# A change to a kernel

A Trainium2 kernel in raw Bass. Each change is traced through the code before it is run; then its result is given, and at the end why.

## The inputs

From the reference program:

~~~python
kernel_name = 'mk_gnn_resnorm_d2_gnn_r8_ef6e15'
~~~

The reference program's inputs, by name, type and shape:

~~~text
x: float32 [6250, 128]
src: int32 [206250]
dst: int32 [206250]
edge_type_8: int32 [206250]
edge_weight: float32 [206250]
L0_gnn_rel_emb: float32 [8, 128, 128]
L1_gnn_W_msg: float32 [128, 128]
L1_gnn_b_msg: float32 [128]
L1_gnn_W_att: float32 [256, 1]
L1_gnn_b_att: float32 [1]
L1_gnn_W_ih: float32 [384, 128]
L1_gnn_b_ih: float32 [384]
L1_gnn_W_hh: float32 [384, 128]
L1_gnn_b_hh: float32 [384]
L1_gnn_gamma: float32 [128]
L1_gnn_beta: float32 [128]
~~~

## The kernel

This version passes the check below. Parts that the changes do not touch are left out, as marked.

~~~python
import concourse.bass as bass
from concourse import mybir
from contextlib import ExitStack
F32 = mybir.dt.float32
I32 = mybir.dt.int32
F16 = mybir.dt.float16
U32 = mybir.dt.uint32
ALU = mybir.AluOpType
ACT = mybir.ActivationFunctionType
AX = mybir.AxisListType
P = 128
NODES = 6250
FEAT = 128
# ... lines 14 to 17 left out
GROUP = TILES * P
# ... lines 19 to 22 left out
WINDOW = 58
WINDOWS = -(-NODES // WINDOW)
BLOCKS = -(-NODES // P)
LAST_ROWS = NODES - (BLOCKS - 1) * P
PADDED = BLOCKS * P
SUM_COLS = PADDED + WINDOW
CHUNK = 448
CHUNKS = PADDED // CHUNK
MSG_ROW = FEAT + 1
MSG_ALL = FEAT + 2
PANEL = 8
PANELS = -(-GROUPS // PANEL)
LAST_PANEL = GROUPS - (PANELS - 1) * PANEL
CHUNK_BLOCKS = 7
COUNT_CHUNKS = BLOCKS // CHUNK_BLOCKS
BANK_BLOCKS = 8
BANKS = -(-BLOCKS // BANK_BLOCKS)
BANK_COLS = BANK_BLOCKS * WINDOW
PANEL_COLS = PANEL * WINDOW
# ... lines 42 to 45 left out
WORDS = 6
ROWS_WORD = 4
COUNT_COLS = BLOCKS * WINDOW
NO_MATCH = -1.0
REL_TURN = 8
REL_TURNS = (BLOCKS - 1) // REL_TURN
BASE_TURN = 1
WORDS_TURN = 2
WORD_STORES = 4
# ... lines 55 to 61 stand in the diff
assert TILE_START[-1] + TILE_WINDOW == WINDOW and PANELS % 2 == 0 and COUNT_CHUNKS * CHUNK_BLOCKS == BLOCKS
assert GROUPS % WORD_STORES == 0 and REL_TURNS * REL_TURN + 1 == BLOCKS and ROUNDS * SLOTS == GROUPS and (BLOCKS - 1) % 4 == 0 and CHUNKS * CHUNK == PADDED
def build(nc, x, src, dst, edge_type, edge_weight, rel_emb, w_msg, b_msg, w_att, b_att, w_ih, b_ih,
          w_hh, b_hh, gamma, beta, out):
    ctx = ExitStack()
    with ctx:
        def sb(name, shape, dt=F32):
            return ctx.enter_context(nc.sbuf_tensor(name, shape, dt))
        def sem(name):
            return ctx.enter_context(nc.semaphore(name))
# ... lines 72 to 74 left out
        edge_table = nc.dram_tensor("edge_table", (P, GROUPS * WORDS * TILES), I32, kind="Internal").ap()
# ... lines 76 to 78 left out
        window_iota_i = sb("window_iota_i", [P, WINDOW], I32)
        window_iota = sb("window_iota", [P, WINDOW])
        window_start_i = sb("window_start_i", [P, WINDOWS], I32)
# ... lines 82 to 84 left out
        table_w = sb("table_w", [P, MSG_ALL])
        table_bias = sb("table_bias", [P, MSG_ALL])
# ... lines 87 to 95 left out
        node_space = sb("node_space", [P, PADDED + SUM_COLS])
        nodes_t = node_space[:, 0:PADDED]
        sums_t = node_space[:, PADDED:]
        att_rows = sb("att_rows", [P, SUM_COLS])
        row_space = sb("row_space", [P, BLOCKS * MSG_ALL])
        node_rows = row_space[:, 0:PADDED]
        msg_rows = row_space[:, :].rearrange("p (b m) -> p b m", b=BLOCKS)
        stage_space = sb("stage_space", [P, COUNT_CHUNKS * CHUNK_BLOCKS * PANEL_COLS // 2])
# ... lines 104 to 108 left out
        words = sb("words", [P, SLOTS, WORDS, TILES], I32)
        words_f = words[:, :, :, :].bitcast(F32)
        edge_words = node_space[:, 0:GROUPS * WORDS * TILES].bitcast(I32)\
            .rearrange("p (g w t) -> p g w t", g=GROUPS, w=WORDS)
        factors = sb("factors", [P, CHUNK_BLOCKS, PANEL_COLS])
# ... lines 114 to 117 left out
        q_panel = sb("q_panel", [P, 2, PANEL_COLS])
# ... lines 119 to 134 left out
        base_row = sb("base_row", [P, PANEL + GROUPS], I32)
        case_i = sb("case_i", [P, 1], I32)
        x_rows = att_rows[:, 0:PADDED]
        raw_src = att_rows[:, 0:GROUP]
        raw_type = att_rows[:, GROUP:2 * GROUP]
        raw_dst_big = att_rows[:, 2 * GROUP:3 * GROUP]
        raw_key = raw_dst_big
        raw_dst = row_space[:, 0:GROUP]
        raw_weight = row_space[:, GROUP:2 * GROUP]
        raw_lo = row_space[:, 2 * GROUP:3 * GROUP]
        w_rows = gather_space[:, 4 * RELS * FEAT:4 * RELS * FEAT + 6 * FEAT].rearrange("p (w g f) -> p w g f", w=2, g=3)
        w_ih_rows = w_rows[:, 0, :, :]
        w_hh_rows = w_rows[:, 1, :, :]
        gru = gather_space[:, 0:12 * CHUNK].rearrange("p (s n c) -> p s n c", s=2, n=6)
        key_iota_i = gather_space[:, 5 * RELS * FEAT:5 * RELS * FEAT + KEYS].bitcast(I32)
        assert 5 * RELS * FEAT + KEYS <= SLOTS * TILES * MSG_ROW
        table_slots = gather_space[:, 0:4 * RELS * FEAT]\
            .rearrange("p (s m) -> p s m", s=4)
# ... lines 153 to 159 stand in the diff
        consts_made = sem("consts_made")
        consts_cast = sem("consts_cast")
        prep_step = sem("prep_step")
        diag_ready = sem("diag_ready")
        base_spread = sem("base_spread")
        base_ready = sem("base_ready")
        starts_made = sem("starts_made")
        base_clear = sem("base_clear")
# ... lines 168 to 173 left out
        words_stored = sem("words_stored")
        gates_turned = sem("gates_turned")
        gates_copied = sem("gates_copied")
        rep_ready = sem("rep_ready")
        x_here = [sem(f"x_here{half}") for half in range(2)]
        x_turned = sem("x_turned")
        xt_copied = sem("xt_copied")
        rel_mm = sem("rel_mm")
# ... lines 182 to 187 stand in the diff
                self.words_here = [sem(f"words_here_{tag}{s}") for s in range(slots)]
                self.rows_here = [sem(f"rows_here_{tag}{s}") for s in range(slots)]
                self.sigmoids_ready = sem(f"sigmoids_ready_{tag}")
                self.shifted = sem(f"shifted_{tag}")
                self.select_ready = sem(f"select_ready_{tag}")
                self.summed = sem(f"summed_{tag}")
                self.added = sem(f"added_{tag}")
        one_window = GatherSems("one", SLOTS)
# ... lines 196 to 207 left out
        x_pads_clear = sem("x_pads_clear")
        x_rows_here = sem("x_rows_here")
        sums_turned = sem("sums_turned")
        rows_added = sem("rows_added")
        row_stats = sem("row_stats")
        norm_step = [sem(f"norm_step{n}") for n in range(len(X1_BATCHES) + len(OUT_BATCHES))]
        std_ready = [sem(f"std_ready{n}") for n in range(len(X1_BATCHES) + len(OUT_BATCHES))]
        x1_rows_ready = sem("x1_rows_ready")
# ... lines 216 to 221 stand in the diff
        att_copied = sem("att_copied")
        att_end_clear = sem("att_end_clear")
        gates_mm = sem("gates_mm")
        rz_ready = sem("rz_ready")
        n_input = sem("n_input")
        n_step = sem("n_step")
        n_ready = sem("n_ready")
        h_step = sem("h_step")
# ... lines 230 to 249 left out
        def quad_blocks(q):
            return range(q * QUAD, min((q + 1) * QUAD, BLOCKS))
        def quad_cols(q):
            return slice(q * QUAD_COLS, min((q + 1) * QUAD_COLS, PADDED))
        def quad_width(q):
            return len(quad_blocks(q)) * P
        def quad_rows(array, q):
            rows = array[q * QUAD_COLS:min((q + 1) * QUAD_COLS, NODES), :]
            blocks = len(quad_blocks(q))
            return rows.rearrange("(b p) f -> p b f", b=blocks), P if blocks > 1 else LAST_ROWS
        def rel_turns(engine, body, first, end):
            with engine.Fori(first, end) as turn:
                for s in range(REL_TURN):
                    body(turn * REL_TURN + s, turn, s)
        def load_edges(engine, to, array, here):
            full = (GROUPS - 1) * GROUP
            engine.dma_start(to[0:GROUPS - 1, :],
                             array[0:full].rearrange("(g e) -> g e", e=GROUP)).then_inc(here, 16)
            engine.dma_start(to[GROUPS - 1:GROUPS, 0:LAST_EDGES],
                             array[full:EDGES].rearrange("(g e) -> g e", g=1)).then_inc(here, 16)
        def msg_block(i):
            return row_space[:, columns(i, MSG_ALL)]
# ... lines 272 to 279 left out
        def over_panels(engine, body):
            with engine.Fori(0, PANELS // 2 - 1) as turn:
                for parity in range(2):
                    body(turn * 2 + parity, turn, parity, PANEL)
# ... lines 284 to 286 left out
        def load_words(sp, g, s, here):
            sp.dma_start(words[:, s, :, :].rearrange("p w t -> p (w t)"),
                         edge_table[:, columns(g, WORD_COLS)]).then_inc(here, 16)
        @block.sync
        def _(sp):
            def load_x(turn, half):
                first = turn * REL_TURN + half * 4
                sp.wait_ge(x_turned, first + 4)
                sp.dma_start(x_slots[:, half * 4:half * 4 + 4, :],
                             x[bass.ds(first * P, 4 * P), :].rearrange("(b p) f -> p b f", b=4))\
                  .then_inc(x_here[half], 16)
            def store_rows(i, turn, s):
                sp.wait_ge(rel_copied, i + 3)
                rows = LAST_ROWS if isinstance(i, int) and i == BLOCKS - 1 else P
                sp.dma_start(rel_table[bass.ds(i * P, rows), :], table_slots[0:rows, s % 4, :])\
                  .then_inc(rel_stored[s % 4], 16)
            load_x(0, 0)
            load_x(0, 1)
            sp.wait_ge(pads_set, 5)
            load_edges(sp, raw_dst_big.bitcast(I32), dst, dst_here)
            load_edges(sp, raw_dst.bitcast(I32), dst, dst_here)
# ... lines 308 to 315 stand in the diff
                    sp.dma_start(x_slots[0:LAST_ROWS, 0, :], x[(BLOCKS - 1) * P:NODES, :])\
                      .then_inc(x_here[0], 16)
                store_rows((REL_TURNS - 1) * REL_TURN + s, REL_TURNS - 1, s)
            store_rows(BLOCKS - 1, REL_TURNS, 0)
            sp.wait_ge(words_stored, 16 * WORD_STORES)
            def words_layer0():
                with sp.Fori(0, ROUNDS) as r:
                    for s in range(SLOTS):
                        g = r * SLOTS + s
                        sp.wait_ge(one_window.added, g + 1)
                        load_words(sp, g, s, one_window.words_here[s])
            def words_all(layer):
                sems = all_windows[layer]
                def run():
                    with sp.Fori(0, GROUPS) as g:
                        sp.wait_ge(sems.added, g * WINDOWS + 1)
                        load_words(sp, g, 0, sems.words_here[0])
                return run
            by_case(sp, words_layer0, words_all(0))
            def counts_layer1():
                for s in range(2):
                    sp.wait_ge(counts_stored[s], 16 * (2 * ROUNDS + 1))
                def load_counts(k, turn, parity, groups):
                    for c in range(COUNT_CHUNKS):
                        sp.wait_ge(factors_ready, k * BLOCKS + (c + 1) * CHUNK_BLOCKS)
                        cols = slice(c * CHUNK_BLOCKS * WINDOW, (c + 1) * CHUNK_BLOCKS * WINDOW)
                        counts_from = count_table[bass.ds(k * PANEL, groups), :, cols]
                        sp.dma_start(counts[:, c, 0:groups, :], counts_from.rearrange("g p n -> p g n"))\
# ... lines 344 to 350 stand in the diff
                      .then_inc(msg_stored[s], 16)
                over_blocks(sp, store_messages)
                words_all(1)()
            by_case(sp, counts_layer1, tables_layer1)
            for q in range(QUADS):
                sp.wait_ge(out_dve, q + 1)
                sp.wait_ge(out_act, min(q + 1, QUADS - 1))
                to, partitions = quad_rows(out, q)
                sp.dma_start(to, node_rows[0:partitions, quad_cols(q)].rearrange("p (b f) -> p b f", f=FEAT))\
                  .then_inc(out_stored, 16)
            sp.wait_ge(out_stored, 16 * QUADS)
        @block.gpsimd
        def _(pool):
            pool.memset(ident[:, :], 0.0).then_inc(ident_made, 1)
            pool.memset(ones[:, :], 1.0).then_inc(consts_made, 1)
            pool.memset(eps[:, :], EPS).then_inc(consts_made, 1)
            pool.wait_ge(ident_made, 1)
            pool.affine_select(out=ident[:, :], in_=ident[:, :], compare_op=ALU.not_equal, fill=1.0,
                               base=0, pattern=[[-1, P]], channel_multiplier=1).then_inc(ident_made, 1)
            for t in range(TILES):
                last = pool.memset(tile_starts[:, t:t + 1], float(TILE_START[t]))
# ... lines 372 to 380 stand in the diff
            pool.dma_start(att_dst[:, :], w_att[FEAT:2 * FEAT, :]).then_inc(weights_here, 16)
            pool.dma_start(table_bias[:, 0:FEAT],
                          b_msg.rearrange("(a f) -> a f", a=1).broadcast_to((P, b_msg.shape[0]))).then_inc(weights_here, 16)
            pool.dma_start(table_bias[:, FEAT:MSG_ROW],
                          b_att.rearrange("(a f) -> a f", a=1).broadcast_to((P, 1))).then_inc(weights_here, 16)
            pool.dma_start(w_ih_rows[:, :, :], w_ih.rearrange("(g p) f -> p g f", p=P)).then_inc(weights_here, 16)
            pool.dma_start(w_hh_rows[:, :, :], w_hh.rearrange("(g p) f -> p g f", p=P)).then_inc(weights_here, 16)
            pool.dma_start(b_ih_c[:, :], b_ih.rearrange("(g p) -> p g", p=P), allow_slow_non_contiguous=True).then_inc(weights_here, 16)
            pool.dma_start(b_hh_c[:, :], b_hh.rearrange("(g p) -> p g", p=P), allow_slow_non_contiguous=True).then_inc(weights_here, 16)
            pool.dma_start(gamma_c[:, :], gamma.rearrange("(p a) -> p a", a=1)).then_inc(weights_here, 16)
            pool.dma_start(beta_c[:, :], beta.rearrange("(p a) -> p a", a=1)).then_inc(weights_here, 16)
            pool.iota(window_iota_i[:, :], pattern=[[1, WINDOW]], base=0, channel_multiplier=0)\
                .then_inc(consts_made, 1)
            pool.iota(key_iota_i, pattern=[[1, KEYS]], base=0, channel_multiplier=0)\
# ... lines 395 to 400 stand in the diff
            for n in range(WORD_STORES):
                pool.wait_ge(rel_copied, WORDS_TURN * REL_TURN + n * 4 + 2)
                pool.dma_start(edge_table[:, columns(n, step * WORD_COLS)],
                               edge_words[:, columns(n, step), :, :].rearrange("p g w t -> p (g w t)"))\
                    .then_inc(words_stored, 16)
            pool.wait_ge(words_stored, 16 * WORD_STORES)
            pool.memset(sums_t[:, :], 0.0).then_inc(sums_clear, 1)
            def gather_group(table, width, plane, s, rows_here):
                pool.sem_inc(gathers_begun, 1)
# ... lines 410 to 421 left out
                sems = all_windows[layer]
                def run():
                    with pool.Fori(0, GROUPS) as g:
                        pool.wait_ge(sems.words_here[0], (g + 1) * 16)
                        gather_group(table, width, ROWS_WORD + layer, 0, sems.rows_here[0])
                return run
            for s in range(4):
                pool.wait_ge(rel_stored[s], 16 * ((BLOCKS - 1) // 4 + (2 if s == 0 else 1)))
# ... lines 430 to 437 stand in the diff
                    for i in range(groups):
                        base = pool.value_load(base_row[0:1, bass.ds(k * PANEL + PANEL + i, 1)], min_val=0,
                                               max_val=NODES - 1)
                        last = pool.tensor_copy(q_panel[:, parity, i * WINDOW:(i + 1) * WINDOW],
                                                att_rows[:, bass.ds(base, WINDOW)])
                    last.then_inc(q_ready, 1)
                pool.wait_ge(att_copied, QUADS + 2)
                pool.wait_ge(att_end_clear, 1)
# ... lines 446 to 452 left out
        def _(act):
            act.sem_inc(rel_copied, 2)
            act.sem_inc(xt_copied, 2)
            act.sem_inc(x1_copied, 2)
            act.sem_inc(counts_out, 1)
            act.sem_inc(sigmoids_ready, 2 * BLOCKS)
            for s in range(2):
                act.sem_inc(counts_stored[s], 16)
            for s in range(4):
                act.sem_inc(rel_stored[s], 16)
                act.sem_inc(msg_stored[s], 16)
            act.dma_start(rel_w[:, :, :], rel_emb.rearrange("r f o -> f r o")).then_inc(rel_w_here, 16)
            def copy_xt(i, turn, s):
                act.wait_ge(x_turned, i + 9)
                act.wait_ge(rel_mm, i + 1)
                nc.scalar.activation(xt_slots[:, s % 2, :], psum[:, 2 + s % 2, 0:P], ACT.Copy)\
                  .then_inc(xt_copied, 1)
            def evacuate(i, turn, s):
                act.wait_ge(rel_mm, i + 3)
                act.wait_ge(rel_stored[s % 4], (turn * 2 + s // 4 + 1) * 16)
                nc.scalar.activation(table_slots[:, s % 4, :].rearrange("p (h m) -> p h m", h=2),
                                     psum[:, 4 + 2 * (s % 2):6 + 2 * (s % 2), :], ACT.Copy)\
                  .then_inc(rel_copied, 1)
            def both(i, turn, s):
                copy_xt(i + 1, turn, (s + 1) % REL_TURN)
                evacuate(i, turn, s)
            copy_xt(0, 0, 0)
            rel_turns(act, both, 0, WORDS_TURN)
            for t in range(TILES):
                act.wait_ge(edges_turned, t + 1)
                nc.scalar.activation(
                    edge_words[:, :, ROWS_WORD:WORDS, t].rearrange("p g w -> p w g"),
                    psum[:, 2 + t % 2, 0:256].rearrange("p (w g) -> p w g", w=2)[:, :, 0:GROUPS],
                    ACT.Copy).then_inc(words_act, 1)
            rel_turns(act, both, WORDS_TURN, REL_TURNS)
            evacuate(BLOCKS - 1, REL_TURNS, 0)
            def counts_layer0():
                with act.Fori(0, ROUNDS) as r:
                    for s in range(SLOTS):
# ... lines 492 to 494 left out
                        for c in range(BANKS):
                            last = nc.scalar.activation(
                                counts_out_slots[:, s % 2, c * BANK_COLS:c * BANK_COLS + bank_width(c)],
                                psum[:, 1 + c, 0:bank_width(c)], ACT.Copy)
# ... lines 499 to 508 left out
            last_quad = (QUADS - 1) * QUAD_COLS
            act.dma_start(x_rows[:, 0:last_quad].rearrange("p (b f) -> p b f", f=FEAT),
                          x[0:last_quad, :].rearrange("(b p) f -> p b f", p=P)).then_inc(x_rows_here, 16)
            act.dma_start(x_rows[0:LAST_ROWS, last_quad:PADDED], x[last_quad:NODES, :]).then_inc(x_rows_here, 16)
            by_case(act, counts_layer0, nothing)
            act.drain().then_inc(sweep_done[0], 1)
            def deviations(n, batch):
                blocks = slice(batch[0] * QUAD, min(batch[1] * QUAD, BLOCKS))
                act.wait_ge(norm_step[n], 5)
                nc.scalar.activation(norm[:, 5, blocks], norm[:, 4, blocks], ACT.Sqrt, bias=eps[:, 0:1])\
                  .then_inc(std_ready[n], 1)
            def copy_att(q):
# ... lines 521 to 526 stand in the diff
                        deviations(n, batch)
                act.wait_ge(x1_turned, q + 1)
                nc.scalar.activation(nodes_t[:, quad_cols(q)], psum[:, 2 + q % 2, 0:quad_width(q)], ACT.Copy)\
# ... lines 530 to 540 stand in the diff
                        act.wait_ge(factors_used, k * BLOCKS + b + 1)
                        nc.scalar.activation(factors[:, b % CHUNK_BLOCKS, 0:groups * WINDOW],
                                             q_panel[:, parity, 0:groups * WINDOW], ACT.Sigmoid,
                                             bias=msg_rows[:, b, FEAT:MSG_ROW]).then_inc(sigmoids_ready, 1)
                over_panels(act, squash)
            def sigmoids_all():
                sems = all_windows[1]
                with act.Fori(0, GROUPS) as g:
                    with act.Fori(0, WINDOWS) as w:
# ... lines 550 to 557 left out
            def gates(j, half):
                act.wait_ge(gates_mm, j + 1)
                for gate in range(2):
                    nc.scalar.activation(gru[:, half, gate, :], psum[:, 4 * half + gate, 0:CHUNK],
                                         ACT.Sigmoid, bias=gate_bias[:, gate:gate + 1]).then_inc(rz_ready, 1)
                act.wait_ge(n_input, j + 1)
                nc.scalar.activation(gru[:, half, 3, :], gru[:, half, 2, :], ACT.Tanh, bias=b_ih_c[:, 2:3])\
                  .then_inc(n_ready, 1)
            with act.Fori(0, CHUNKS // 2) as r:
                for half in (1, 0):
                    gates(r * 2 + 1 - half, half)
# ... lines 569 to 571 left out
            def scale_h(q):
                nc.scalar.activation(sums_t[:, quad_cols(q)], sums_t[:, quad_cols(q)], ACT.Identity,
                                     bias=bn[:, 6:7], scale=bn[:, 4:5]).then_inc(y_scaled, 1)
            def out_rows(n):
# ... lines 576 to 578 left out
                for q in range(first, end):
                    for i in quad_blocks(q)[1::2]:
# ... lines 581 to 583 left out
                    if len(quad_blocks(q)) > 1:
# ... lines 585 to 587 left out
            for q in range(QUADS):
                if q + 2 < QUADS:
                    scale_h(q + 2)
                act.wait_ge(y_turned, q + 1)
                nc.scalar.activation(node_rows[:, quad_cols(q)], psum[:, q % 4, 0:quad_width(q)], ACT.Copy)\
                  .then_inc(y_copied, 1)
                for n, (first, end) in enumerate(OUT_BATCHES):
                    if q == min(end + 1, QUADS - 1):
                        out_rows(n)
        @block.tensor
        def _(pe):
            pe.sem_inc(rel_mm, 2)
            pe.sem_inc(x_turned, REL_TURN)
            pe.sem_inc(one_window.summed, 2)
            pe.sem_inc(hot_used, HOT_SLOTS)
            pe.sem_inc(factors_used, CHUNK_BLOCKS)
            def turn_x(i, turn, s):
                pe.wait_ge(x_here[s // 4], (turn + 1) * 16)
                pe.wait_ge(xt_copied, i + 1)
                nc.tensor.transpose(psum[:, 2 + s % 2, 0:P], x_slots[:, s, :], ident[:, :])\
                  .then_inc(x_turned, 1)
            def multiply_x(i, turn, s):
                pe.wait_ge(xt_copied, i + 3)
                pe.wait_ge(rel_copied, i + 1)
                for half in range(2):
                    last = nc.tensor.matmul(psum[:, 4 + 2 * (s % 2) + half, :], xt_slots[:, s % 2, :],
                                            rel_w[:, 4 * half:4 * half + 4, :].rearrange("p r o -> p (r o)"),
                                            start=True, stop=True)
                last.then_inc(rel_mm, 1)
            def both(i, turn, s):
                turn_x(i + 1, turn + (s + 1) // REL_TURN, (s + 1) % REL_TURN)
                multiply_x(i, turn, s)
            pe.wait_ge(ident_made, 2)
            turn_x(0, 0, 0)
            pe.wait_ge(rel_w_here, 16)
            rel_turns(pe, both, 0, BASE_TURN)
            pe.wait_ge(consts_made, 4)
            pe.wait_ge(diag_ready, 2)
            for n in range(2):
                last = nc.tensor.matmul(psum[:, 0, n * GROUPS:(n + 1) * GROUPS], ones[0:GROUPS, :],
                                        diag[0:GROUPS, n, :], start=True, stop=True)
# ... lines 629 to 634 stand in the diff
                if t >= 2:
                    pe.wait_ge(words_act, t - 1)
                    pe.wait_ge(words_dve, t - 1)
                for w, plane in enumerate(planes):
                    last = nc.tensor.transpose(psum[:, t % 2 + 2 * (w // 4), (w % 4) * P:(w % 4) * P + GROUPS],
                                               plane[0:GROUPS, t * P:(t + 1) * P],
                                               ident[0:GROUPS, 0:GROUPS])
                last.then_inc(edges_turned, 1)
            pe.wait_ge(weights_here, 12 * 16)
            pe.wait_ge(words_dve, TILES)
            for gate in range(3):
                nc.tensor.transpose(psum[:, 0, gate * P:(gate + 1) * P], w_ih_rows[:, gate, :], ident[:, :])
                last = nc.tensor.transpose(psum[:, 1, gate * P:(gate + 1) * P], w_hh_rows[:, gate, :],
# ... lines 648 to 654 left out
            pe.wait_ge(rel_copied, BLOCKS + 2)
            def sum_group(s, half, bank, sems):
                for t in range(TILES):
                    last = nc.tensor.matmul(psum[:, bank, 0:WINDOW], gathered[:, s, t, 0:FEAT],
                                            select[:, half, t, :], start=(t == 0), stop=(t == TILES - 1))
# ... lines 660 to 673 left out
            def count_tile(t, slot):
                for c in range(BANKS):
                    blocks = min(BANK_BLOCKS, BLOCKS - c * BANK_BLOCKS)
                    to = psum[:, 1 + c, 0:BANK_COLS].rearrange("p (h w) -> p h w", h=BANK_BLOCKS)
                    keys = slice(c * BANK_BLOCKS * TILE_WINDOW, (c * BANK_BLOCKS + blocks) * TILE_WINDOW)
                    last = nc.tensor.matmul(
                        to[:, 0:blocks, TILE_START[t]:TILE_START[t] + TILE_WINDOW], lo_hot[:, slot, :],
                        key_hot[:, slot, keys].rearrange("p (h w) -> p h w", h=blocks),
# ... lines 682 to 688 stand in the diff
                        pe.wait_ge(factors_ready, (k + 1) * BLOCKS + b + 1)
                        nc.tensor.matmul(psum[:, parity, 0:groups * WINDOW], msg_rows[:, b, 0:FEAT],
                                         factors[:, b % CHUNK_BLOCKS, 0:groups * WINDOW],
                                         start=(b == 0), stop=(b == BLOCKS - 1)).then_inc(factors_used, 1)
                over_panels(pe, multiply)
            def sum_all(layer):
                sems = all_windows[layer]
                def run():
# ... lines 697 to 703 left out
            def turn_quad(q, bank, blocks_from):
                for n, i in enumerate(quad_blocks(q)):
                    last = nc.tensor.transpose(psum[:, bank, n * P:(n + 1) * P],
# ... lines 707 to 709 left out
            def turn_sums(q):
                pe.wait_ge(rows_added, q + 1)
                turn_quad(q, q % 2, sums_t).then_inc(sums_turned, 1)
            def multiply_x1(q):
                pe.wait_ge(x1_copied, q + 3)
                pe.wait_ge(att_copied, q + 1)
                nc.tensor.matmul(psum[:, 6 + q % 2, 0:quad_width(q)], att_dst_rep[:, :],
                                 nodes_t[:, quad_cols(q)], start=True, stop=True).then_inc(att_mm, 1)
# ... lines 718 to 724 stand in the diff
                    if i % 2 == 1 or i == BLOCKS - 1:
                        last.then_inc(msg_mm, 1)
            pe.wait_ge(rep_ready, 1)
            for q in range(AHEAD):
                turn_sums(q)
            for q in range(QUADS):
                if q + AHEAD < QUADS:
                    turn_sums(q + AHEAD)
# ... lines 733 to 737 left out
            multiply_x1(QUADS - 1)
            by_case(pe, products_layer1, sum_all(1))
            def gate_products(j, half, first):
                pe.wait_ge(h_ready, j + 1)
                cols = bass.ds(j * CHUNK, CHUNK)
                for gate in range(3):
                    nc.tensor.matmul(psum[:, 4 * half + gate, 0:CHUNK], w_hh_t[:, gate, :], nodes_t[:, cols],
# ... lines 745 to 747 left out
                for gate in range(2):
                    nc.tensor.matmul(psum[:, 4 * half + gate, 0:CHUNK], w_ih_t[:, gate, :], sums_t[:, cols],
                                     start=False, stop=True)
                nc.tensor.matmul(psum[:, 4 * half + 3, 0:CHUNK], w_ih_t[:, 2, :], sums_t[:, cols],
# ... lines 752 to 754 left out
            with pe.Fori(1, CHUNKS // 2) as r:
                for half in (1, 0):
                    gate_products(r * 2 + 1 - half, half, False)
            for q in range(QUADS):
                pe.wait_ge(y_scaled, q + 1)
                pe.wait_ge(y_copied, q + 1)
                for n, i in enumerate(quad_blocks(q)):
                    to = psum[:, q % 4, n * P:(n + 1) * P]
                    nc.tensor.matmul(to, nodes_t[:, columns(i, P)], ident[:, :], start=True, stop=False)
                    last = nc.tensor.matmul(to, sums_t[:, columns(i, P)], ident[:, :], start=False, stop=True)
                last.then_inc(y_turned, 1)
        @block.vector
# ... lines 767 to 773 stand in the diff
            dve.sem_inc(one_window.select_ready, 2)
            dve.sem_inc(one_window.added, SLOTS)
            dve.sem_inc(factors_ready, BLOCKS)
            dve.sem_inc(panel_added, 1)
            for layer in range(2):
                dve.sem_inc(all_windows[layer].added, 1)
            tail = slice(LAST_EDGES, GROUP)
            v.memset(x_rows[:, (QUADS - 1) * QUAD_COLS:PADDED], 0.0).then_inc(x_pads_clear, 1)
            v.memset(table_bias[:, MSG_ROW:MSG_ALL], 0.0).then_inc(bias_clear, 1)
            v.memset(raw_dst_big.bitcast(I32)[96:P, tail], 1 << 20).then_inc(pads_set, 1)
            v.memset(raw_dst.bitcast(I32)[96:P, tail], int(NO_MATCH)).then_inc(pads_set, 1)
            v.memset(raw_src[96:P, tail], 0.0).then_inc(pads_set, 1)
            v.memset(raw_type[96:P, tail], 0.0).then_inc(pads_set, 1)
            v.memset(raw_weight[96:P, tail], 0.0).then_inc(pads_set, 1)
# ... lines 788 to 799 left out
            step(v.tensor_reduce(lo[g, 0:TILES], tiles(raw_dst_big.bitcast(I32)), AX.X, ALU.min),
                 v.tensor_reduce(hi[g, :], tiles(raw_dst.bitcast(I32)), AX.X, ALU.max))
            step(v.tensor_reduce(lo[g, TILES:TILES + 1], lo[g, 0:TILES], AX.X, ALU.min),
                 v.tensor_sub(hi[g, :], hi[g, :], starts),
                 v.tensor_sub(low_miss[g, :], starts, lo[g, 0:TILES]))
            group_lo = lo[g, TILES:TILES + 1]
            step(v.tensor_scalar(hi[g, :], hi[g, :], group_lo, float(TILE_WINDOW - 1), ALU.subtract, ALU.subtract),
                 v.tensor_scalar(low_miss[g, :], low_miss[g, :], group_lo, None, ALU.add))
            step(v.tensor_tensor(miss[g, 0:TILES], hi[g, :], low_miss[g, :], ALU.max))
            step(v.tensor_reduce(miss[g, TILES:TILES + 1], miss[g, 0:TILES], AX.X, ALU.max))
            dve.wait_ge(ident_made, 2)
# ... lines 811 to 817 stand in the diff
                                 ALU.arith_shift_right))
            step(v.tensor_copy(raw_lo[g, :], raw_lo.bitcast(I32)[g, :]),
                 v.tensor_copy(raw_src[g, :], raw_src.bitcast(I32)[g, :]),
                 v.tensor_copy(raw_dst[g, :], raw_dst.bitcast(I32)[g, :]))
            step(v.scalar_tensor_tensor(raw_type[g, :], raw_src[g, :], float(RELS), raw_type.bitcast(I32)[g, :],
                                        ALU.mult, ALU.add))
            dve.wait_ge(base_spread, 1)
            step(v.tensor_reduce(case[:, 0:1], psum[:, 0, GROUPS:2 * GROUPS], AX.X, ALU.max))
# ... lines 826 to 828 left out
            step(v.tensor_mul(group_base[g, :], group_lo, case[g, 1:2]),
                 v.tensor_copy(case_i[:, :], case[:, 0:1]),
                 v.tensor_scalar(base_row[:, PANEL:PANEL + GROUPS], psum[:, 0, 0:GROUPS], case[:, 1:2], None, ALU.mult))
            step(v.tensor_scalar(raw_dst[g, :], raw_dst[g, :], group_base[g, :], None, ALU.subtract))
            step(v.scalar_tensor_tensor(raw_key[g, :], raw_key.bitcast(I32)[g, :], float(TILE_WINDOW),
                                        raw_dst[g, :], ALU.mult, ALU.add))
            v.tensor_sub(tiles(raw_key), tiles(raw_key),
                         starts.rearrange("g (t e) -> g t e", e=1).broadcast_to((GROUPS, TILES, P)))\
             .then_inc(planes_ready, 1)
            dve.drain().then_inc(base_ready, 1)
            for t in range(TILES):
                dve.wait_ge(edges_turned, t + 1)
                v.tensor_copy(edge_words[:, :, 0:ROWS_WORD, t].rearrange("p g w -> p w g").bitcast(F32),
                              psum[:, t % 2, :].rearrange("p (w g) -> p w g", w=ROWS_WORD)[:, :, 0:GROUPS])\
# ... lines 843 to 849 left out
            v.tensor_copy(w_ih_t[:, :, :].rearrange("p g o -> p (g o)"), psum[:, 0, 0:3 * P])
            v.tensor_copy(w_hh_t[:, :, :].rearrange("p g o -> p (g o)"), psum[:, 1, 0:3 * P])
# ... lines 852 to 855 left out
            def select_tile(layer, t, s, half, places):
                if layer == 0:
                    return v.tensor_scalar(select[:, half, t, :], window_iota[:, :], places[:, t:t + 1],
                                           words_f[:, s, 1, t:t + 1], ALU.is_equal, ALU.mult)
                return v.scalar_tensor_tensor(select[:, half, t, :], window_iota[:, :], places[:, t:t + 1],
                                              select[:, half, t, :], ALU.is_equal, ALU.mult)
            def add_window(entry, columns_from, added, done):
                base = dve.value_load(base_row[0:1, bass.ds(entry, 1)], min_val=0, max_val=NODES - 1)
                dve.wait_ge(added, done)
                to = sums_t[:, bass.ds(base, WINDOW)]
                v.tensor_add(to, to, columns_from).then_inc(added, 1)
            def layer0():
# ... lines 868 to 874 left out
                def group(g, r, s, select_next):
# ... lines 876 to 882 left out
                        v.tensor_scalar(lo_hot[:, slot, :], key_iota[:, 0:P],
                                        words_f[:, s, 3, t:t + 1], None, ALU.is_equal).then_inc(hot_ready, 1)
                    dve.wait_ge(sems.summed, g + 3)
                    add_window(g + PANEL, psum[:, 0, 0:WINDOW], sems.added, g + SLOTS)
                select_group(0, 0, 0)
                with dve.Fori(0, ROUNDS - 1) as r:
                    for s in range(SLOTS):
                        group(r * SLOTS + s, r, s, True)
# ... lines 891 to 898 stand in the diff
                        factor = factors[:, b % CHUNK_BLOCKS, 0:groups * WINDOW]\
                            .rearrange("p (g w) -> p g w", g=groups)
                        cols = slice(b % CHUNK_BLOCKS * WINDOW, (b % CHUNK_BLOCKS + 1) * WINDOW)
                        if b % CHUNK_BLOCKS == 0:
                            dve.wait_ge(counts_here[c], (k + 1) * 16)
                        dve.wait_ge(sigmoids_ready, (k + 2) * BLOCKS + b + 1)
                        v.tensor_mul(factor, factor, counts[:, c, 0:groups, cols]).then_inc(factors_ready, 1)
                        if b in range(3, 3 + 2 * PANEL, 2):
                            add_before(k, (b - 3) // 2, 1 - parity)
                def add_before(k, i, bank):
                    if i == 0:
                        dve.wait_ge(factors_used, k * BLOCKS + CHUNK_BLOCKS)
                    add_window(k * PANEL + i, psum[:, bank, i * WINDOW:(i + 1) * WINDOW], panel_added,
# ... lines 912 to 915 left out
            def sweep_all(layer):
                sems = all_windows[layer]
                def run():
                    with dve.Fori(0, GROUPS) as g:
                        with dve.Fori(0, WINDOWS) as w:
# ... lines 921 to 933 left out
                            to = sums_t[:, bass.ds(w * WINDOW, WINDOW)]
                            v.tensor_add(to, to, psum[:, 0, 0:WINDOW]).then_inc(sems.added, 1)
                return run
            dve.wait_ge(consts_cast, 3)
            dve.wait_ge(sums_clear, 1)
            by_case(dve, layer0, sweep_all(0))
            dve.drain().then_inc(sweep_done[0], 1)
            def quad_stats(q, done):
                for i in quad_blocks(q):
                    last = v.bn_stats(stats[:, i, :], node_rows[:, columns(i, P)])
                last.then_inc(done, 1)
            def add_rows(q):
                dve.wait_ge(sums_turned, q + 1)
                v.tensor_add(node_rows[:, quad_cols(q)], x_rows[:, quad_cols(q)],
                             psum[:, q % 2, 0:quad_width(q)]).then_inc(rows_added, 1)
                dve.wait_ge(rows_added, q + 3)
                quad_stats(q, row_stats)
# ... lines 951 to 964 left out
                dve.wait_ge(std_ready[n], 1)
                v.reciprocal(norm[:, 6, b], norm[:, 5, b]).then_inc(sems, 1)
                dve.wait_ge(sems, 6)
                v.scalar_tensor_tensor(norm[:, 1, b], norm[:, 0, b], -1.0, norm[:, 6, b], ALU.mult, ALU.mult)\
                 .then_inc(sems, 1)
            def x1_rows(q):
                for i in quad_blocks(q):
                    last = v.tensor_scalar(node_rows[:, columns(i, P)], node_rows[:, columns(i, P)],
# ... lines 973 to 1001 stand in the diff
                cols = bass.ds(j * CHUNK, CHUNK)
                slot = gru[:, half, :, :]
                dve.wait_ge(rz_ready, j * 2 + 2)
                v.scalar_tensor_tensor(slot[:, 4, :], psum[:, 4 * half + 2, 0:CHUNK], b_hh_c[:, 2:3],
                                       slot[:, 0, :], ALU.add, ALU.mult).then_inc(n_step, 1)
                dve.wait_ge(n_step, j + 1)
                v.tensor_add(slot[:, 2, :], slot[:, 4, :], psum[:, 4 * half + 3, 0:CHUNK]).then_inc(n_input, 1)
                dve.wait_ge(n_ready, j + 1)
                v.tensor_sub(slot[:, 5, :], nodes_t[:, cols], slot[:, 3, :]).then_inc(h_step, 1)
# ... lines 1011 to 1013 left out
                v.tensor_add(sums_t[:, cols], slot[:, 5, :], slot[:, 3, :]).then_inc(h_ready, 1)
                dve.wait_ge(h_ready, j + 3)
                v.bn_stats(bn_stats[:, columns(j, 1), :].rearrange("p i s -> p (i s)"),
                           sums_t[:, bass.ds(j * CHUNK, valid)]).then_inc(h_stats, 1)
            with dve.Fori(0, CHUNKS // 2 - 1) as r:
                for half in (1, 0):
                    update(r * 2 + 1 - half, half, CHUNK)
# ... lines 1021 to 1032 left out
            for n, (first, end) in enumerate(OUT_BATCHES):
# ... lines 1034 to 1038 left out
                for q in range(first, end):
                    for i in quad_blocks(q)[::2]:
# ... lines 1041 to 1044 left out
INPUTS = ["x", "src", "dst", "edge_type_8", "edge_weight", "L0_gnn_rel_emb", "L1_gnn_W_msg",
# ... lines 1046 to 1062 left out
~~~

## The check

Each version is built for the chip and then run in the instruction-level simulator with its race detector on. The run must end, and the outputs must be finite and agree with the reference within bounds. A version can fail by a data race, a semaphore race, a deadlock, NaN or inf, wrong values, a read of memory that it has not written, or a refusal by the build. The simulator fills memory that was never written with NaN and refuses most reads of bytes that still belong to an earlier tile.

## Change 1, to the kernel above

~~~diff
--- before.py
+++ after.py
@@ -55,7 +55,6 @@
 QUAD = 4
 QUAD_COLS = QUAD * P
 QUADS = -(-BLOCKS // QUAD)
-PAIRS = -(-BLOCKS // 2)
 X1_BATCHES = ((0, 5), (5, 9), (9, QUADS))
 AHEAD = X1_BATCHES[0][1]
 OUT_BATCHES = ((0, 4), (4, 8), (8, 11), (11, QUADS))
@@ -153,7 +152,8 @@
         psum = ctx.enter_context(nc.psum_tensor("psum", [P, 8, 512], F32))
         pads_set = sem("pads_set")
         dst_here = sem("dst_here")
-        raw_here = sem("raw_here")
+        src_type_here = sem("src_type_here")
+        edge_weights_here = sem("edge_weights_here")
         rel_w_here = sem("rel_w_here")
         weights_here = sem("weights_here")
         ident_made = sem("ident_made")
@@ -182,6 +182,7 @@
         rel_copied = sem("rel_copied")
         rel_stored = [sem(f"rel_stored{s}") for s in range(4)]
         sums_clear = sem("sums_clear")
+        bank_clear = sem("bank_clear")
         gathers_begun = sem("gathers_begun")
         class GatherSems:
             def __init__(self, tag, slots):
@@ -216,6 +217,7 @@
         x1_turned = sem("x1_turned")
         x1_copied = sem("x1_copied")
         msg_mm = sem("msg_mm")
+        msg_copied = sem("msg_copied")
         msg_biased = sem("msg_biased")
         msg_stored = [sem(f"msg_stored{s}") for s in range(4)]
         att_mm = sem("att_mm")
@@ -308,8 +310,9 @@
             with sp.Fori(0, REL_TURNS - 1) as turn:
                 for half in range(2):
                     for s in range(half * 4, half * 4 + 4):
+                        if s % 4 == 2:
+                            load_x(turn + 1, half)
                         store_rows(turn * REL_TURN + s, turn, s)
-                    load_x(turn + 1, half)
             for s in range(REL_TURN):
                 if s == 4:
                     sp.wait_ge(x_turned, BLOCKS - 4)
@@ -344,7 +347,7 @@
                           .then_inc(counts_here[c], 16)
                 over_panels(sp, load_counts)
             def tables_layer1():
-                sp.wait_ge(msg_biased, PAIRS + 2)
+                sp.wait_ge(msg_biased, QUADS)
                 def store_messages(i, r, s):
                     rows = LAST_ROWS if isinstance(i, int) and i == BLOCKS - 1 else P
                     sp.dma_start(msg_table[bass.ds(i * P, rows), :], msg_block(i)[0:rows, 0:MSG_ROW])\
@@ -372,9 +375,8 @@
             last.then_inc(starts_made, 1)
             pool.memset(base_row[:, :], 0).then_inc(base_clear, 1)
             pool.wait_ge(pads_set, 5)
-            load_edges(pool, raw_src.bitcast(I32), src, raw_here)
-            load_edges(pool, raw_type.bitcast(I32), edge_type, raw_here)
-            load_edges(pool, raw_weight, edge_weight, raw_here)
+            load_edges(pool, raw_src.bitcast(I32), src, src_type_here)
+            load_edges(pool, raw_type.bitcast(I32), edge_type, src_type_here)
             pool.dma_start(table_w[:, 0:FEAT], w_msg).then_inc(weights_here, 16)
             pool.dma_start(table_w[:, FEAT:MSG_ROW], w_att[0:FEAT, :]).then_inc(weights_here, 16)
             pool.dma_start(table_w[:, MSG_ROW:MSG_ALL], w_att[FEAT:2 * FEAT, :]).then_inc(weights_here, 16)
@@ -395,6 +397,8 @@
                 .then_inc(key_iota_made, 1)
             pool.iota(window_start_i[:, :], pattern=[[WINDOW, WINDOWS]], base=0, channel_multiplier=0)\
                 .then_inc(consts_made, 1)
+            pool.wait_ge(rel_copied, 8 + 2)
+            load_edges(pool, raw_weight, edge_weight, edge_weights_here)
             pool.wait_ge(words_dve, TILES)
             pool.wait_ge(words_act, TILES)
             step = GROUPS // WORD_STORES
@@ -430,8 +434,23 @@
             pool.wait_ge(base_ready, 1)
             pool.wait_ge(consts_cast, 3)
             by_case(pool, gather_layer0, gather_all(0, rel_table_rows, FEAT))
-            pool.wait_ge(rows_added, QUADS + 2)
-            pool.memset(sums_t[:, :], 0.0).then_inc(sums_clear, 1)
+            def clear_sums(q):
+                pool.wait_ge(rows_added, q + 3)
+                last_col = SUM_COLS if q == QUADS - 1 else quad_cols(q).stop
+                pool.memset(sums_t[:, q * QUAD_COLS:last_col], 0.0).then_inc(sums_clear, 1)
+            def bias_messages(q):
+                blocks = quad_blocks(q)
+                pool.wait_ge(msg_copied, blocks[-1] // 2 + 3)
+                rows = row_space[:, blocks[0] * MSG_ALL:(blocks[-1] + 1) * MSG_ALL]\
+                    .rearrange("p (b m) -> p b m", b=len(blocks))
+                pool.tensor_add(rows, rows, table_bias[:, :].rearrange("p (b m) -> p b m", b=1)
+                                .broadcast_to((P, len(blocks), MSG_ALL))).then_inc(msg_biased, 1)
+            pool.wait_ge(weights_here, 12 * 16)
+            for q in range(QUADS + AHEAD):
+                if q < QUADS:
+                    clear_sums(q)
+                if q >= AHEAD:
+                    bias_messages(q - AHEAD)
             def q_windows():
                 def fill(k, turn, parity, groups):
                     pool.wait_ge(sigmoids_ready, (k + 1) * BLOCKS)
@@ -521,6 +540,12 @@
                 act.wait_ge(att_mm, q + 1)
                 nc.scalar.activation(att_rows[:, quad_cols(q)], psum[:, 6 + q % 2, 0:quad_width(q)], ACT.Copy)\
                   .then_inc(att_copied, 1)
+            def copy_messages(q):
+                for i in quad_blocks(q)[::2]:
+                    act.wait_ge(msg_mm, i // 2 + 1)
+                    cols = min(2, BLOCKS - i) * MSG_ALL
+                    nc.scalar.activation(row_space[:, i * MSG_ALL:i * MSG_ALL + cols],
+                                         psum[:, 4 + i // 2 % 2, 0:cols], ACT.Copy).then_inc(msg_copied, 1)
             for q in range(QUADS):
                 for n, batch in enumerate(X1_BATCHES):
                     if batch[1] == q + AHEAD:
@@ -530,11 +555,13 @@
                   .then_inc(x1_copied, 1)
                 if q >= 1:
                     copy_att(q - 1)
+                    copy_messages(q - 1)
             copy_att(QUADS - 1)
+            copy_messages(QUADS - 1)
             act.wait_ge(att_copied, QUADS + 2)
             act.wait_ge(att_end_clear, 1)
             def sigmoids_layer1():
-                act.wait_ge(msg_biased, PAIRS + 2)
+                act.wait_ge(msg_biased, QUADS)
                 def squash(k, turn, parity, groups):
                     act.wait_ge(q_ready, k + 1)
                     for b in range(BLOCKS):
@@ -629,6 +656,7 @@
             last.then_inc(base_spread, 1)
             rel_turns(pe, both, BASE_TURN, WORDS_TURN)
             pe.wait_ge(planes_ready, 1)
+            pe.wait_ge(edge_weights_here, 2 * 16)
             pe.wait_ge(xt_copied, WORDS_TURN * REL_TURN + 3)
             planes = (raw_dst, raw_weight, raw_key, raw_lo, raw_type, raw_src)
             for t in range(TILES):
@@ -682,7 +710,7 @@
                         start=(t == 0), stop=(t == TILES - 1), skip_group_check=True)
                 last.then_inc(hot_used, 1)
             def products_layer1():
-                pe.wait_ge(msg_biased, PAIRS + 2)
+                pe.wait_ge(msg_biased, QUADS)
                 def multiply(k, turn, parity, groups):
                     pe.wait_ge(panel_added, k * PANEL + 1)
                     for b in range(BLOCKS):
@@ -718,7 +746,7 @@
                 for i in quad_blocks(q):
                     pair = i // 2
                     if i % 2 == 0:
-                        pe.wait_ge(msg_biased, pair + 1)
+                        pe.wait_ge(msg_copied, pair + 1)
                     last = nc.tensor.matmul(
                         psum[:, 4 + pair % 2, i % 2 * MSG_ALL:(i % 2 + 1) * MSG_ALL],
                         nodes_t[:, columns(i, P)], table_w[:, :], start=True, stop=True)
@@ -767,7 +795,7 @@
         def _(dve):
             v = nc.vector
             dve.sem_inc(rows_added, 2)
-            dve.sem_inc(msg_biased, 2)
+            dve.sem_inc(msg_copied, 2)
             dve.sem_inc(att_copied, 2)
             dve.sem_inc(h_ready, 2)
             dve.sem_inc(y_copied, 4)
@@ -811,7 +839,7 @@
             v.tensor_scalar(diag[g, 0, :], ident[g, g], group_lo, None, ALU.mult).then_inc(diag_ready, 1)
             v.tensor_scalar(diag[g, 1, :], ident[g, g], miss[g, TILES:TILES + 1], None, ALU.mult)\
              .then_inc(diag_ready, 1)
-            dve.wait_ge(raw_here, 6 * 16)
+            dve.wait_ge(src_type_here, 4 * 16)
             step(v.tensor_scalar(raw_lo.bitcast(I32)[g, :], raw_src.bitcast(I32)[g, :], P - 1, None,
                                  ALU.bitwise_and),
                  v.tensor_scalar(raw_key.bitcast(I32)[g, :], raw_src.bitcast(I32)[g, :], 7, None,
@@ -891,8 +919,8 @@
                 for s in range(SLOTS):
                     group((ROUNDS - 1) * SLOTS + s, ROUNDS - 1, s, s < SLOTS - 1)
             def layer1():
-                v.memset(psum[:, 1, 0:PANEL_COLS], 0.0).then_inc(sums_clear, 1)
-                dve.wait_ge(sums_clear, 3)
+                v.memset(psum[:, 1, 0:PANEL_COLS], 0.0).then_inc(bank_clear, 1)
+                dve.wait_ge(bank_clear, 1)
                 def scale(k, turn, parity, groups):
                     for b in range(BLOCKS):
                         c = b // CHUNK_BLOCKS
@@ -973,29 +1001,16 @@
                                            norm[:, 0, i:i + 1], norm[:, 6, i:i + 1],
                                            ALU.subtract, ALU.mult)
                 last.then_inc(x1_rows_ready, 1)
-            def bias_messages(q):
-                for i in quad_blocks(q)[::2]:
-                    dve.wait_ge(msg_mm, i // 2 + 1)
-                    blocks = min(2, BLOCKS - i)
-                    v.tensor_add(
-                        row_space[:, i * MSG_ALL:(i + blocks) * MSG_ALL].rearrange("p (b m) -> p b m", b=blocks),
-                        psum[:, 4 + i // 2 % 2, 0:blocks * MSG_ALL].rearrange("p (b m) -> p b m", b=blocks),
-                        table_bias[:, :].rearrange("p (b m) -> p b m", b=1).broadcast_to((P, blocks, MSG_ALL)))\
-                     .then_inc(msg_biased, 1)
             dve.wait_ge(x_rows_here, 32)
-            for q in range(QUADS + AHEAD):
-                if q < QUADS:
-                    add_rows(q)
+            for q in range(QUADS):
+                add_rows(q)
                 for n, (first, end) in enumerate(X1_BATCHES):
                     if q == end - 1:
                         normalisers(n, first, end, row_stats)
                         for b in range(first, end):
                             x1_rows(b)
-                if q >= AHEAD + 1:
-                    bias_messages(q - AHEAD - 1)
-            bias_messages(QUADS - 1)
             v.memset(att_rows[:, PADDED:SUM_COLS], 0.0).then_inc(att_end_clear, 1)
-            dve.wait_ge(sums_clear, 2)
+            dve.wait_ge(sums_clear, 1 + QUADS)
             by_case(dve, layer1, sweep_all(1))
             dve.drain().then_inc(sweep_done[1], 1)
             def update(j, half, valid):
~~~

### Trace

1. Hunks in order.
- `PAIRS` is deleted. `raw_here` is split into `src_type_here` and `edge_weights_here`; `bank_clear` and `msg_copied` are new.
- SP: `load_x(turn + 1, half)` moves before the third store of its half. `tables_layer1` waits `msg_biased` at `QUADS`.
- Pool: the `raw_weight` load moves behind `rel_copied` 10. The single `sums_t` memset becomes 13 pieces interleaved with a new `bias_messages` in SBUF.
- ACT: new `copy_messages`, from PSUM banks 4 and 5 to `row_space`.
- PE: new wait on `edge_weights_here`; message matmuls wait `msg_copied`.
- DVE: `msg_copied` gets the +2 preset; the wait becomes `src_type_here` 64; `bank_clear` guards bank 1; the message work is removed; `sums_clear` is awaited at `1 + QUADS`.

Constants: BLOCKS 49, QUADS 13, AHEAD 5, PADDED 6272, SUM_COLS 6330, MSG_ALL 130.

2. SP load order. Could the earlier load overwrite x slots still in use, or block a store that the load depends on? `load_x(1, 0)` waits `x_turned` 12; the preset is 8, so blocks 0 to 3 have left slots 0 to 3. `turn_x(3)` needs `xt_copied` 4, that is copies 0 and 1, which need no store. `load_x(1, 1)` waits 16, so block 7 is turned. That turn sits in PE `both(6)`, after `multiply_x(5)`, which needs `rel_copied` 6, or evacuations 0 to 3. Evacuation 0 to 3 needs only the preset `rel_stored` of 16. `copy_xt(5)` stands ahead of `evacuate(4)`. A middle turn shifts these numbers by 8, and its stores 0, 1, 4, 5 precede as needed: evacuation `i+4` waits for store `i`, and block 7's turn of the same turn needs no later evacuation than 3. The last trip loads turn 5. No cycle.

3. Late `raw_weight`. Is Pool stuck at `rel_copied` 10? The preset is 2, so evacuations 0 to 7 are needed. PE runs `rel_turns(pe, both, 0, BASE_TURN)` before waiting on `consts_made` 4, and the four increments (ones, eps, two iotas) precede Pool's new wait. `both(7)` turns block 8 using `load_x(1, 0)`, covered above. The wait is met.

Does anybody read the weights early? The printed DVE steps between the old wait and `planes_ready` name src, type, key, lo and dst, never `raw_weight`. PE transposes it after `pe.wait_ge(edge_weights_here, 2 * 16)`; `load_edges` gives two increments of 16, and only the full 32 is waited for. The pad memset was awaited at `pads_set` 5, and its columns are disjoint from the last row's DMA. `src_type_here` collects four DMAs, 64. Both counts are exact.

4. Piecewise clear. Does `clear_sums(q)` wipe a quad before its transpose? `rows_added` is preset to 2, and `add_rows(q)` brings it to q+3 after waiting `sums_turned` q+1. Thus q=0 waits 3 and q=12 waits 15, each after PE read exactly that quad. The pieces are 512 columns wide; the last runs 6144 to 6330 through `SUM_COLS`, so the 58 end columns are included. Pool raises `sums_clear` to 1 before layer 0, then 14 after the loop; DVE waits 14 before `by_case`. The DVE memset formerly sharing that semaphore now has its own, so no other printed increment can meet the wait.

5. New Pool add: operands. Both inputs and the output are SBUF fp32, with partitions in dim 0; the Trainium skill bars GpSimd from PSUM only, and none is touched. `table_bias` columns 0 to 128 come from the weight DMAs: three into `table_w` and nine others make 12, and Pool now waits `weights_here` 192. Column 129 is written by a DVE memset signalled on `bias_clear`, on which Pool does not visibly wait. Is that unordered? DVE later runs `dve.drain().then_inc(base_ready, 1)`, and Pool has `pool.wait_ge(base_ready, 1)` long before. The Trainium skill's PSUM page says drain waits for the engine to go fully idle, so that line orders it.

6. Message counts. `msg_copied` starts at 2. PE pair 0 waits 1, pair 1 waits 2, pair 2 waits 3, which means pair 0 was copied from bank 4. Pair 24 waits 25, meaning pair 22 was copied. ACT waits `msg_mm` i//2+1 per pair; PE increments at odd i and at 48, so 25 in all. Block 48 copies 130 columns, which its matmul wrote; the others copy 260. Pool waits 4 for q=0 (pairs 0 and 1), 16 for q=6 (pairs up to 13), 27 for q=12 (all 25). All match. The preset comes from DVE and the rest from ACT: PE's first wait can be met only by DVE, and ACT's first copy follows PE, so the increments are ordered.

7. Aliasing of `row_space`. Messages of quad q fill columns 520q to 520(q+1), while `node_rows` quads are 512 wide. Quad 0 reaches 8 columns into node quad 1; quad 4 ends at 2600, 40 into node quad 5; quad 11 ends at 6240, 96 into quad 12. May ACT overwrite rows not yet transposed? In iteration q ACT first waits `x1_turned` q+1, and only then runs `copy_messages(q - 1)`. So quad q-1's write meets a node quad q already turned, and DVE finished normalising it before that turn. Later `add_rows` write only higher columns. Pool's in-place add covers the same range after `msg_copied`, inheriting that order. Quad 12 ends at 6370, the width of `row_space`.

8. Deadlock among PE, ACT and DVE. The body around lines 733 to 737 is left out; the trailing `multiply_x1(QUADS - 1)` shows that message products trail by one quad. ACT at q=4 waits for the second batch's statistics, which need `add_rows(8)`, hence `turn_sums(8)`, issued by PE at q=3. PE at q=3 needs message copies of quad 1, made by ACT at q=2. At q=8 ACT needs `add_rows(12)`, turned by PE at q=7, whose message work needs copies ACT made at q=6. Pool waits on these engines, but none of them waits on Pool until `msg_biased` and `sums_clear` afterwards. At Pool's q=5, `clear_sums(5)` before `bias_messages(0)` delays only Pool. No circular wait appears.

9. Removed DVE waits on `msg_mm`. What now runs earlier? The end memset of `att_rows` touches columns 6272 to 6330, outside every `copy_att`. The bank 1 memset follows `sums_clear` 14, therefore after DVE's own last reads of banks 0 and 1; PE meanwhile uses banks 2 to 7. Product panel 1 enters bank 1 only after `panel_added` 9. DVE's `factors` writes wait on sigmoids, which follow `msg_biased`. No bank conflict remains.

10. Consumers. ACT, PE and SP wait `msg_biased` 13; Pool gives exactly 13, and the DVE preset of 2 is gone. Bias and attention columns are therefore complete before sigmoid, product or store. The same fp32 sum is formed in two steps, so values keep.

11. Weighing. No fault was found. The riskiest new access is ACT's copy over the shifted `node_rows` alias, closed by `act.wait_ge(x1_turned, q + 1)`; next is `table_bias` on Pool, closed by the drained `base_ready`. The version is expected to pass.

Verdict before the run: it passes the check (chance of passing: 88 in 100).

### Result

The version passed the check.

## Why change 1 passed

A near version failed with a data race:

~~~text
RaceCondition: Single-core race (core 0)
READ(att_rows) without proper synchronization with prior op WRITE(att_rows) that updates raw_here to 16, but this READ only waited on raw_here >= 0. The prior op is SDMA packets on SWDGE queue 0 (qPoolDynamic) engines 0,1,2,3,4,5,6,7,8,9,10,11,12,13,14,15 (#14 on engine 0).
Prior Instruction I-612 :  PL DMACopy wait:S[rel_copied]>=7 out=[dt.int32@att_rows_set+1664:[[6330, 123], [1, 1664]]] in=[dt.int32@in_edge_type_8_set:[[1664, 123], [1, 1664]]] queue=qPoolDynamic mode=Copy oob_is_err=True cce_op=AluOpType.bypass single_packet=False ant_dge_precooked=False  update:S[raw_here]+=16
[cut]
~~~

From that version to this one:

~~~diff
--- before.py
+++ after.py
@@ -153,6 +153,6 @@
         pads_set = sem("pads_set")
         dst_here = sem("dst_here")
-        src_here = sem("src_here")
-        raw_here = sem("raw_here")
+        src_type_here = sem("src_type_here")
+        edge_weights_here = sem("edge_weights_here")
         rel_w_here = sem("rel_w_here")
         weights_here = sem("weights_here")
@@ -376,5 +376,6 @@
             pool.memset(base_row[:, :], 0).then_inc(base_clear, 1)
             pool.wait_ge(pads_set, 5)
-            load_edges(pool, raw_src.bitcast(I32), src, src_here)
+            load_edges(pool, raw_src.bitcast(I32), src, src_type_here)
+            load_edges(pool, raw_type.bitcast(I32), edge_type, src_type_here)
             pool.dma_start(table_w[:, 0:FEAT], w_msg).then_inc(weights_here, 16)
             pool.dma_start(table_w[:, FEAT:MSG_ROW], w_att[0:FEAT, :]).then_inc(weights_here, 16)
@@ -397,8 +398,6 @@
             pool.iota(window_start_i[:, :], pattern=[[WINDOW, WINDOWS]], base=0, channel_multiplier=0)\
                 .then_inc(consts_made, 1)
-            pool.wait_ge(rel_copied, 5 + 2)
-            load_edges(pool, raw_type.bitcast(I32), edge_type, raw_here)
             pool.wait_ge(rel_copied, 8 + 2)
-            load_edges(pool, raw_weight, edge_weight, raw_here)
+            load_edges(pool, raw_weight, edge_weight, edge_weights_here)
             pool.wait_ge(words_dve, TILES)
             pool.wait_ge(words_act, TILES)
@@ -658,5 +657,5 @@
             rel_turns(pe, both, BASE_TURN, WORDS_TURN)
             pe.wait_ge(planes_ready, 1)
-            pe.wait_ge(raw_here, 4 * 16)
+            pe.wait_ge(edge_weights_here, 2 * 16)
             pe.wait_ge(xt_copied, WORDS_TURN * REL_TURN + 3)
             planes = (raw_dst, raw_weight, raw_key, raw_lo, raw_type, raw_src)
@@ -841,5 +840,5 @@
             v.tensor_scalar(diag[g, 1, :], ident[g, g], miss[g, TILES:TILES + 1], None, ALU.mult)\
              .then_inc(diag_ready, 1)
-            dve.wait_ge(src_here, 2 * 16)
+            dve.wait_ge(src_type_here, 4 * 16)
             step(v.tensor_scalar(raw_lo.bitcast(I32)[g, :], raw_src.bitcast(I32)[g, :], P - 1, None,
                                  ALU.bitwise_and),
~~~

The place most easily broken is DVE's read of `raw_type`. The code computes `raw_type` in place with `raw_type.bitcast(I32)[g, :]` as an input, and the only printed wait ahead of it for the source and type loads is the one on `src_type_here`. That wait must therefore cover the type DMAs as well as the source DMAs. `dve.wait_ge(src_type_here, 4 * 16)` does: two `load_edges` calls give four DMAs, 64 in full. The weights, which no printed DVE step reads, can arrive late, because PE waits `edge_weights_here` at 32 before transposing them.

The near version loaded types after `pool.wait_ge(rel_copied, 5 + 2)` into `raw_here`, while DVE waited only `src_here` at 32. The message shows this: I-612 waits `rel_copied` at 7, writes `att_rows` at column 1664 (the start of `raw_type`) from `edge_type`, and raises `raw_here`; the reader waited on `raw_here >= 0`, that is, not at all. The cut message does not name the reader. In the near version PE waits `raw_here` at 64 before it transposes `raw_type`, so the one printed reader of `raw_type` with no wait on `raw_here` is that `scalar_tensor_tensor`. In the kernel before the change, `dve.wait_ge(raw_here, 6 * 16)` covered all six loads.

The deciding rule is in the Trainium skill's DMA page: a DMA's data has landed only once its semaphore has the full count. The simulator's pass settles nothing about the chip; no chip run is shown.

The trace in hindsight. The forecast was right. Step 3 decided it: it counted `src_type_here` to four DMAs and 64, listed type among the arrays DVE reads before `planes_ready`, and gave the late weights to PE's wait at 32. Step 8 rested partly on the left-out PE loop body, inferred from the trailing `multiply_x1(QUADS - 1)`; the pass settles that the simulated run does not deadlock there. Step 3's claim that DVE leaves the weights alone covered printed lines only, and the pass reported no race on them.

To carry over. When one load semaphore is split so that some loads can start later, list every array that each engine reads, in-place inputs included, and check that all DMAs of each are counted by its own wait or by one that another engine passed before the signal it waits for, as DVE's before `planes_ready`.
